# A change to a kernel

A Trainium2 kernel in Tile. Each change is traced through the code before it is run; then its result is given, and at the end why.

## The inputs

From the reference program:

~~~python
kernel_name = 'mk_flamingo_gated_d2_seqx_r8_573f72'
~~~

The reference program's inputs, by name, type and shape:

~~~text
x: float32 [8, 128, 512]
ctx_4096: float32 [8, 128, 512]
mask_BxSxS2_bk0: bool [8, 128, 128]
g_xattn: float32 [2]
g_ffn: float32 [2]
L0_xattn_position_bias: float32 [32, 128, 128]
L0_xattn_ln_weight: float32 [512]
L0_xattn_w_q: float32 [4096, 512]
L0_xattn_w_k: float32 [4096, 512]
L0_xattn_w_v: float32 [4096, 512]
L0_xattn_w_out: float32 [512, 4096]
L0_ffn_qweight: int32 [64, 512]
L0_ffn_qzeros: int32 [4, 64]
L0_ffn_scales: float32 [4, 512]
L0_ffn_bias: float32 [512]
L1_xattn_Wq_w: float32 [512, 512]
L1_xattn_Wq_b: float32 [512]
L1_xattn_Wk_w: float32 [512, 512]
L1_xattn_Wk_b: float32 [512]
L1_xattn_fn_w: float32 [512]
L1_xattn_qn_w: float32 [512]
L1_xattn_kn_w: float32 [512]
L1_ffn_base_W: float32 [512, 512]
L1_ffn_base_b: float32 [512]
L1_ffn_router_W: float32 [15, 512]
L1_ffn_router_b: float32 [15]
L1_ffn_A: float32 [8, 16, 512]
L1_ffn_B: float32 [8, 512, 16]
L1_ffn_expert_map: int32 [15]
~~~

## The kernel

This version passes the check below. Parts that the changes do not touch are left out, as marked.

~~~python
from contextlib import ExitStack, contextmanager
import concourse.bass as bass
import concourse.tile as tile
from concourse import mybir
from concourse.masks import make_identity
from concourse._compat import with_exitstack
F32 = mybir.dt.float32
F32R = mybir.dt.float32r
BF16 = mybir.dt.bfloat16
I32 = mybir.dt.int32
U8 = mybir.dt.uint8
AF = mybir.ActivationFunctionType
ALU = mybir.AluOpType
AX = mybir.AxisListType
P = 128
NB = 8
D = 512
NDC = D // P
H = 32
NP = H // 2
NU = 2 * H
HALF = NB // 2
BY_PAIR = [b for j in range(HALF) for b in (j, j + HALF)]
NR = 15
Q32 = 32
NQ = P // Q32
NE = 8
RANK = 16
MASKED = 1e30
BANKS = {"mm": 3, "sc": 2, "av": 3}
TAGS = {
    "page": 14, "v": 15, "wo": 8, "raw": 7, "kq": 6, "s": 3, "moved": 2, "pT": 2, "bias": 2,
    "pr": 4, "sel": 4,
}
LAG = 3
OUT_LAG = 6
def pipeline(starts):
    starts, running = list(starts), []
    while starts or running:
        if starts:
            running = starts.pop(0)[::-1] + running
        left = []
        for c in running:
            try:
                next(c)
                left.append(c)
            except StopIteration:
                pass
        running = left
@with_exitstack
def kernel_body(
    ctx: ExitStack,
    tc: tile.TileContext,
    x: bass.AP,
    cx: bass.AP,
    ctxT: bass.AP,
    mask: bass.AP,
    g_xattn: bass.AP,
# ... lines 59 to 61 left out
    wq: bass.AP,
    wk: bass.AP,
    wv: bass.AP,
    wo: bass.AP,
# ... lines 66 to 85 left out
):
    ORD = (mybir.EngineType.PE,)
    SC_NAMES = ("k", "h1", "h2", "h3")
    nc = tc.nc
    sb = ctx.enter_context(tc.tile_pool(name="sb", bufs=1))
    small = ctx.enter_context(tc.tile_pool(name="small", bufs=3))
    dram = ctx.enter_context(tc.tile_pool(name="dram", bufs=2, space=bass.MemoryType.DRAM))
    psum = ctx.enter_context(tc.tile_pool(name="psum", bufs=1, space=bass.MemoryType.PSUM))
    def keep(shape, name, dtype=F32):
        return sb.tile(shape, dtype, tag=name, name=name)
    def slot(shape, tag, name, dtype=F32):
        return sb.tile(shape, dtype, tag=tag, name=name, bufs=TAGS[tag])
    def page(shape, name, dtype=F32R):
        return slot(shape, "page", name, dtype)
    def wide_row(tag, name, dtype=F32):
        return slot([P, D], tag, name, dtype)
    def ptile(shape, tag, name):
        return psum.tile(shape, F32, tag=tag, name=name, bufs=BANKS[tag])
    def wide(t):
        return t.bitcast(F32)
    marks = {}
    def mark(name, inst):
        marks[name] = inst.ins
    @contextmanager
    def behind(*names):
        with ExitStack() as stack:
            for name in names:
                stack.enter_context(tc.issue_after(marks[name]))
            yield
    @contextmanager
    def in_order(*engines):
        traced = nc.cur_bb.bb.instructions
        start = len(traced)
        yield
        for engine in engines:
            last = None
            for inst in nc.cur_bb.bb.instructions[start:]:
                if inst.engine == engine:
                    if last is not None:
                        tc.add_manual_dep(
                            inst,
                            last.name,
                            mybir.DependencyInfo(
                                mybir.DependencyClass.NoSync, mybir.DependencyReason.DATA
                            ),
                            reason="in order",
                        )
                    last = inst
    def split(high, low, src, low_engine=None):
        mark("high", nc.scalar.copy(high, src))
        mark("low", (low_engine or nc.vector).tensor_tensor(low, src, wide(high), ALU.subtract))
    def product(out, terms, start=True, stop=True, **more):
        n = len(terms)
        for i, ((lh, ll), (rh, rl)) in enumerate(terms):
            first, last = start and i == 0, stop and i == n - 1
            nc.tensor.matmul(out, lhsT=lh, rhs=rh, start=first, stop=False, **more)
            nc.tensor.matmul(out, lhsT=lh, rhs=rl, start=False, stop=False, **more)
            nc.tensor.matmul(out, lhsT=ll, rhs=rh, start=False, stop=last, **more)
    RIGHT = {"P1": "B11", "P5": "T1", "P6": "T2", "P2": "B21", "P7": "T3", "P4": "T4", "P3": "B22"}
    HK = NDC // 2
    N = HK * P
    def left_parts(a11, a12, a21, a22, more, engine, put):
# ... lines 148 to 164 left out
        yield
    def seven(name, left, right, kept, done, tokens=None):
        shape = [P, HALF * P] if tokens is None else [P, 2, N]
        def times(out, which, start, stop):
            w, t = left[which], right[RIGHT[which]]
            if tokens is None:
                terms = [
                    (
                        (w[:, 0, bass.ts(dc, P)], w[:, 1, bass.ts(dc, P)]),
                        (t[:, 0, dc, :], t[:, 1, dc, :]),
                    )
                    for dc in range(HK)
                ]
                product(out, terms, start, stop, skip_group_check=True)
                return
            for j in range(2):
                cols = bass.ts(2 * tokens + j, P)
                terms = [
                    (
                        (t[:, 0, dc, cols], t[:, 1, dc, cols]),
                        (w[:, 0, bass.ts(dc, N)], w[:, 1, bass.ts(dc, N)]),
                    )
                    for dc in range(HK)
                ]
                product(out[:, j, :], terms, start and j == 0, stop, skip_group_check=True)
        c1 = ptile(shape, "mm", f"c1_{name}")
        times(c1, "P1", True, False)
        c11 = kept(0, 0)
        mark("copy", nc.scalar.copy(c11, c1))
        yield
        c3 = ptile(shape, "av", f"c3_{name}")
        times(c3, "P5", True, False)
        yield
        times(c1, "P6", False, False)
        c12 = kept(0, 1)
        mark("copy", nc.scalar.copy(c12, c1))
        yield
        c2 = ptile(shape, "sc", f"c2_{name}")
        times(c2, "P2", True, True)
        mark("add", nc.vector.tensor_tensor(c11, c2, c11, ALU.add))
        done(0, 0, c11)
        yield
        times(c1, "P7", False, False)
        c22 = kept(1, 1)
        mark("copy", nc.scalar.copy(c22, c1))
        nc.vector.tensor_tensor(c22, c3, c22, ALU.add)
        done(1, 1, c22)
        yield
        times(c1, "P4", False, True)
        c21 = kept(1, 0)
        mark("copy", nc.scalar.copy(c21, c1))
        done(1, 0, c21)
        yield
        times(c3, "P3", False, True)
        nc.vector.tensor_tensor(c12, c3, c12, ALU.add)
        done(0, 1, c12)
        yield
    def run(steps):
        for _ in steps:
            pass
    raws = {}
    def load(key, src, shape=(P, D)):
        t = slot(list(shape), "raw", f"raw_{key}")
        nc.sync.dma_start(out=t, in_=src)
        raws[key] = t
    def load_pair(kind, p):
        if p < NP:
            w = {"wk": wk, "wq": wq}[kind]
            for h in (2 * p, 2 * p + 1):
                load(f"{kind}_{h}", w[:, h])
    LEFT = ("P1", "P5", "P6", "P2", "P7", "P4", "P3")
    def pair_sums(kind, p):
        one, two = (raws.pop(f"{kind}_{h}") for h in (2 * p, 2 * p + 1))
        more = wide_row("raw", f"more_{kind}{p}")
        a11, a12, a21, a22, s1, s2 = (
            t[:, i * N : (i + 1) * N] for t in (one, two, more) for i in range(2)
        )
        nc.vector.tensor_tensor(s1, a21, a22, ALU.add)
        nc.vector.tensor_tensor(s2, s1, a11, ALU.subtract)
        nc.vector.tensor_tensor(a21, a11, a21, ALU.subtract)
        return dict(zip(LEFT, (a11, s1, s2, a12, a21, a22, s1)))
    def pair_parts(kind, p, sums, parts, by_pool=()):
        for which in LEFT:
            t = parts[which] = slot([P, 2, N], "v", f"{kind}{which}_{p}", F32R)
            with behind("copy"):
                split(t[:, 0], t[:, 1], sums[which], nc.gpsimd if which in by_pool else nc.vector)
            if which == "P2":
                nc.vector.tensor_tensor(sums["P3"], sums["P2"], sums["P6"], ALU.subtract)
            yield
    def load_quad(g):
        for i in range(2):
            for j in range(2):
                if g < H // 4:
                    load(f"wv{i}{j}_{g}", wv[:, 2 * g + i, 2 * j : 2 * j + 2])
                else:
                    src = wk1[:, 2 * j : 2 * j + 2, i * N : (i + 1) * N]
                    load(f"wv{i}{j}_{g}", src, (P, 2, N))
    quads = {}
    def quad_parts(g):
        blocks = [raws.pop(f"wv{i}{j}_{g}") for i in range(2) for j in range(2)]
        if g == H // 4:
            for n, t in enumerate(blocks):
                factor = fnw_p[:, n % 2 * 2 : n % 2 * 2 + 2].unsqueeze(2).to_broadcast([P, 2, N])
                nc.gpsimd.tensor_tensor(t, t, factor, ALU.mult)
            blocks = [t.rearrange("p a n -> p (a n)") for t in blocks]
        more = wide_row("raw", f"more_wv{g}")
        parts = quads[g] = {}
        pages = []
        def put(which, src):
            if len(parts) % 2 == 0:
                pages.append(page([P, 2, 2, D], f"wv{which}_{g}"))
            t = pages[-1][:, len(parts) % 2]
            by_vector = g < 2 and len(parts) % 2
            split(t[:, 0], t[:, 1], src, nc.vector if by_vector else nc.gpsimd)
            parts[which] = t
        yield from left_parts(*blocks, more, nc.vector if g < 2 else nc.gpsimd, put)
    wos = {}
    def load_wo(h):
        if h < H:
            load(f"wo_{h}", wo[:, h])
    def split_wo(h):
        t = raws.pop(f"wo_{h}")
        high, low = (wide_row("wo", f"wo_{n}{h}", F32R) for n in "hl")
        split(high, low, t, nc.gpsimd)
        wos[h] = high, low
    biases = {}
    def load_bias(g):
        if g < NP:
            t = slot([P, 2, P], "bias", f"bias_{g}")
            nc.sync.dma_start(out=t, in_=pbias[:, g * 2 : (g + 1) * 2])
            biases[g] = t
    load_pair("wk", 0)
    cx_raw = {}
    for half, dcs in ((0, (0, 1)), (1, (0, 1, 2, 3)), (0, (2, 3))):
        for dc in dcs:
            t = wide_row("wo", f"cxraw{half}{dc}")
            nc.sync.dma_start(out=t, in_=ctxT[:, dc, half * HALF * P : (half + 1) * HALF * P])
            cx_raw[half, dc] = t
    load_pair("wk", 1)
    lnw = wide_row("pT", "lnw")
    nc.sync.dma_start(out=lnw, in_=ln_w.partition_broadcast(P))
    xs = [keep([P, D], f"x{b}") for b in range(NB)]
    for b in BY_PAIR:
        nc.sync.dma_start(out=xs[b], in_=x[b])
    gates_in = keep([P, 4], "gates_in")
    nc.sync.dma_start(out=gates_in[:, 0:2], in_=g_xattn.partition_broadcast(P))
    nc.sync.dma_start(out=gates_in[:, 2:4], in_=g_ffn.partition_broadcast(P))
    mask_u8 = slot([P, NB, P], "moved", "mask_u8", U8)
    nc.sync.dma_start(out=mask_u8, in_=mask.rearrange("b q k -> q b k"))
    load_bias(0)
    ident = keep([P, P], "ident")
    make_identity(nc, ident)
    neghalf = keep([P, NB], "neghalf")
    nc.gpsimd.memset(neghalf, -0.5)
    tg = keep([P, 4], "tg")
    nc.scalar.activation(tg, gates_in, AF.Tanh)
    tgx0, tgx1, tgf0, tgf1 = (tg[:, i : i + 1] for i in range(4))
    def inverse_root(dst, ss, eps):
        nc.gpsimd.tensor_scalar(ss, ss, 1.0 / D, eps, ALU.mult, ALU.add)
        rsqrt(dst, ss)
    def rsqrt(dst, src):
        mark(
            "root", nc.gpsimd.tensor_tensor(dst, src, neghalf[:, : src.shape[1]], ALU.pow)
        )
    def over_free(w, n=P):
        return w.unsqueeze(2).to_broadcast([P, NDC, n])
    stats = keep([P, NB, 8], "stats")
    def normed(b):
        nc.vector.bn_stats(stats[:, b, 2:8], xs[b])
        nc.vector.bn_aggr(stats[:, b, 0:2], stats[:, b, 2:8])
        mean, var, r12 = (stats[:, b, i : i + 1] for i in range(3))
        nc.gpsimd.tensor_scalar(r12, var, 1.0 + 1e-5, 1e-10, ALU.mult, ALU.add)
        rsqrt(r12, r12)
        xq_b = wide_row("wo", f"xq_{b}")
        nc.vector.scalar_tensor_tensor(xq_b, xs[b], mean, lnw, ALU.subtract, ALU.mult)
        mark("xq", nc.scalar.activation(xq_b, xq_b, AF.Copy, scale=r12))
        return xq_b
    def right_pages(name):
        return {n: page([P, 2, HK, HALF * P], f"{name}{n}") for n in RIGHT.values()}
    def context_operands():
        ops = right_pages("cx")
        ops["B12"] = page([P, 2, HK, HALF * P], "cxB12")
        blocks = {
            n: [cx_raw.pop((half, 2 * inner + i)) for i in range(HK)]
            for n, half, inner in (("B11", 0, 0), ("B12", 1, 0), ("B21", 0, 1), ("B22", 1, 1))
        }
        def put(n, i, src):
            o = ops[n]
            split(o[:, 0, i, :], o[:, 1, i, :], src, (nc.gpsimd, nc.vector)[i])
        for n, pair in blocks.items():
            for i, t in enumerate(pair):
                put(n, i, t)
        yield ops
        b11, b12, b21, b22 = blocks.values()
        for n, dst, one, two in (
            ("T1", b11, b12, b11), ("T2", b11, b22, b11), ("T3", b12, b22, b12), ("T4", b21, b21, b11)
        ):
            for i in range(HK):
                nc.vector.tensor_tensor(dst[i], one[i], two[i], ALU.subtract)
                put(n, i, dst[i])
        yield ops
    def query_operands():
        ops = right_pages("xq")
        for j in range(HALF):
            rows = [normed(j), normed(j + HALF)]
            blocks = []
            for half in range(2):
                tp = ptile([P, NDC, P], ("av", "sc")[half], f"tpx_{j}_{half}")
                for dc in range(NDC):
                    nc.tensor.transpose(tp[:, dc, :], rows[half][:, bass.ts(dc, P)], ident)
                blocks += [tp[:, :HK], tp[:, HK:]]
            b11, b21, b12, b22 = blocks
            cols = bass.ts(j, P)
            def high(n, src):
                nc.scalar.copy(ops[n][:, 0, :, cols], src)
            def low(n, src, engine):
                o = ops[n]
                engine.tensor_tensor(o[:, 1, :, cols], src, wide(o[:, 0, :, cols]), ALU.subtract)
            def put(n, src):
                high(n, src)
                low(n, src, nc.gpsimd)
            def block(name):
                return slot([P, HK, P], "wo", f"x{name}_{j}")
# ... lines 388 to 390 left out
            for n, src in straight:
                high(n, src)
            nc.vector.tensor_tensor(t1, b12, first, ALU.subtract)
            nc.vector.tensor_tensor(t2, b22, t1, ALU.subtract)
            nc.vector.tensor_tensor(t4, b21, t2, ALU.subtract)
            for n, src in straight:
                low(n, src, nc.vector)
            yield
            nc.gpsimd.tensor_tensor(t3, t2, first, ALU.subtract)
            put("T1", t1)
            put("T2", t2)
# ... lines 402 to 405 left out
    stored = {
        (kind, p): dram.tile(
            [P, 4, HALF * P], F32, tag=f"{kind}{p}", name=f"{kind}_{p}", bufs=1
        )
        for kind in ("keys", "queries")
        for p in range(NP)
    }
    def project(kind, p, left, right):
        def kept(i, half):
            return slot([P, HALF * P], "kq", f"{kind}{i}{half}_{p}")
        def done(i, half, t):
            nc.sync.dma_start(out=stored[kind, p][:, 2 * i + half], in_=t)
        return seven(f"{kind[0]}{p}", left, right, kept, done)
    def project_plainly(kind, p, left, right):
        banks = {}
        for inner in range(2):
            for half in range(2):
                for i in range(2):
                    if inner == 0:
                        tag = ("mm", "av")[half]
                        banks[i, half] = ptile([P, HALF * P], tag, f"c{i}{half}_{kind[0]}{p}")
                    w, t = left[i], right[f"B{inner + 1}{half + 1}"]
                    terms = [
                        (
                            tuple(part[:, bass.ts(2 * inner + dc, P)] for part in w),
                            (t[:, 0, dc, :], t[:, 1, dc, :]),
                        )
                        for dc in range(HK)
                    ]
                    product(banks[i, half], terms, inner == 0, inner == 1)
        for (i, half), c in banks.items():
            t = slot([P, HALF * P], "kq", f"{kind}{i}{half}_{p}")
            mark("copy", nc.scalar.copy(t, c))
            nc.sync.dma_start(out=stored[kind, p][:, 2 * i + half], in_=t)
    fetched = {}
    def fetch(u):
        if u < NU:
            p, r = divmod(u, 4)
            half, i = divmod(r, 2)
            for kind in ("queries", "keys"):
                t = slot([P, HALF * P], "kq" if u > 2 else "wo", f"{kind[0]}_{u}")
                nc.sync.dma_start(out=t, in_=stored[kind, p][:, 2 * i + half])
                fetched[kind, u] = t
    def residual(i):
        bs = slice(2 * i, 2 * i + 2)
        mean, var = stats[:, bs, 0], stats[:, bs, 1]
        r, m = stats[:, bs, 3], stats[:, bs, 4]
        nc.gpsimd.tensor_scalar_add(r, var, 1e-5)
        rsqrt(r, r)
        nc.vector.tensor_scalar(r, r, tgx0, None, ALU.mult)
        nc.vector.scalar_tensor_tensor(m, mean, -1.0, r, ALU.mult, ALU.mult)
        nc.vector.tensor_scalar_add(r, r, 1.0)
        for b in range(2 * i, 2 * i + 2):
            nc.scalar.activation(
                xs[b], xs[b], AF.Identity, bias=stats[:, b, 4:5], scale=stats[:, b, 3:4]
            )
    def by_block(t):
        return t.rearrange("p b (n k) -> p n b k", k=Q32)
    mneg = keep([P, 2, NQ, HALF, Q32], "mneg", BF16)
    anykey = keep([P, NB], "anykey")
    masked = keep([P, 1], "masked")
    nc.gpsimd.memset(masked, -MASKED)
    def prep_mask():
        for half in range(2):
            bs = slice(half * HALF, (half + 1) * HALF)
            nc.scalar.activation(
                mneg[:, half], by_block(mask_u8[:, bs]), AF.Identity, scale=MASKED, bias=masked
            )
        nc.vector.tensor_reduce(anykey, mask_u8, AX.X, ALU.max)
    values_of, attns, probs = {}, {}, {}
    def value_steps(g, jj):
        def kept(n, half):
            return slot([P, 2, N], "v", f"v{n}{half}{jj}_{g}")
        def done(n, half, t):
            values_of[2 * g + n, half, jj] = t
        return seven(f"v{g}{jj}", quads[g], of_context, kept, done, jj)
    def where(u):
        p, r = divmod(u, 4)
        half, i = divmod(r, 2)
        return 2 * p + i, half
    def add_masks(u):
        h, half = where(u)
        s = slot([P, NQ, HALF, Q32], "s", f"s_{u}")
        bias = biases[h // 2][:, h % 2, :].rearrange("p (n k) -> p n k", k=Q32)
        with behind(*(f"norm{u - 2}",) * (u > 1)):
            nc.gpsimd.tensor_tensor(
                s, mneg[:, half], bias.unsqueeze(2).to_broadcast([P, NQ, HALF, Q32]), ALU.add
            )
        return s
    def scores(u, s):
        _, half = where(u)
        q, k = fetched.pop(("queries", u)), fetched.pop(("keys", u))
        bs = slice(half * HALF, (half + 1) * HALF)
        ps = ptile([P, HALF, P], "sc", f"sc_{u}")
        for j in range(HALF):
            cols = bass.ts(j, P)
            nc.tensor.matmul(ps[:, j, :], lhsT=q[:, cols], rhs=k[:, cols], start=True, stop=True)
        nc.vector.tensor_tensor(s, by_block(ps), s, ALU.add)
        nm = small.tile([P, HALF], F32, tag="nm", name=f"nm_{u}")
        mark(
            "max",
            nc.vector.tensor_reduce(
                nm, s.rearrange("p n b k -> p b n k"), AX.XY, ALU.max, negate=True
            ),
        )
        if u > 1:
            with behind("max"):
                transpose_probs(u - 2)
        sm = small.tile([P, HALF], F32, tag="sm", name=f"sm_{u}")
        for j in range(HALF):
            one = s[:, :, j, :]
            e = nc.scalar.activation(
                one, one, AF.Exp, bias=nm[:, j : j + 1], accum_out=sm[:, j : j + 1]
            )
        mark("exp", e)
        rs = small.tile([P, HALF], F32, tag="rs", name=f"rs_{u}")
        nc.vector.reciprocal(rs, sm)
        mark("rs", nc.vector.tensor_tensor(rs, rs, anykey[:, bs], ALU.mult))
        factors = rs.unsqueeze(1).unsqueeze(3).to_broadcast([P, NQ, HALF, Q32])
        mark(f"norm{u}", nc.gpsimd.tensor_tensor(s, s, factors, ALU.mult))
        probs[u] = s
    def store_probs(u):
        s = probs.pop(u)
        through = dram.tile([P, NQ, HALF * Q32], F32, tag="through", name=f"through_{u}")
        mark("through", nc.sync.dma_start(out=through, in_=s.rearrange("p n b k -> p n (b k)")))
        probs[u] = through
    def move_probs(u):
        moved = slot([P, NQ, HALF, Q32], "moved", f"moved_{u}")
        blocks = probs[u].rearrange("(i q) n f -> n q i f", q=Q32)
        for j in range(NQ):
            nc.sync.dma_start(
                out=moved[bass.ts(j, Q32)].rearrange("p i b k -> p i (b k)"), in_=blocks[j]
            )
        probs[u] = moved
    def transpose_probs(u):
        t = slot([P, HALF, P], "pT", f"pT_{u}")
        nc.vector.transpose(by_block(t), probs[u])
        probs[u] = t
    def attend(u):
        h, half = where(u)
        p, i = divmod(h, 2)
        pT = probs.pop(u)
        if i == 0:
            attns[p, half] = page([P, 2, 2, HALF, P], f"a_{p}_{half}")
        a = attns[p, half][:, i]
        ah, al = a[:, 0], a[:, 1]
        cols = bass.ts(i, P)
        av = ptile([P, HALF, P], "av", f"av_{u}")
        for b in range(HALF):
            v = values_of[p, half, b // 2][:, b % 2, :]
            nc.tensor.matmul(av[:, b, :], lhsT=v[:, cols], rhs=pT[:, b, :], start=True, stop=True)
        mark("a", nc.scalar.copy(ah, av))
        mark("al", nc.vector.tensor_tensor(al, av, wide(ah), ALU.subtract))
    cols_all = keep([P, NB, 60], "cols")
    places = {}
    def col(name, b, n=1):
        if name not in places:
            places[name] = sum(m for _, m in places.values()), n
        at, n = places[name]
        assert at + n <= 60
        return cols_all[:, b, at : at + n]
    def add_to_x(b, ps, factor, then=None):
        out = {} if then is None else {"accum_out": col(f"sum{then}", b)}
        mark(
            "x", nc.vector.scalar_tensor_tensor(xs[b], ps, factor, xs[b], ALU.mult, ALU.add, **out)
        )
    def project_out(p, b):
        half, j = divmod(b, HALF)
        ps = ptile([P, D], "mm", f"pso_{p}_{b}")
        product(
            ps,
            [
                (tuple(attns[p, half][:, i, part, j, :] for part in range(2)), wos[2 * p + i])
                for i in range(2)
            ],
        )
        add_to_x(b, ps, tgx0, "h1" if p == NP - 1 else None)
    rcs = keep([P, NB], "rcs")
    fnw_p, knw, qnw = (keep([P, NDC], n) for n in ("fnw_p", "knw", "qnw"))
    for t, src in ((fnw_p, fn_wp), (knw, kn_wp), (qnw, qn_wp)):
        nc.sync.dma_start(out=t, in_=src)
    def put_away(name, shape):
        return dram.tile(shape, F32, tag=name, name=name, bufs=1)
    NS = (D + NR + 1) // 2
    ffn_kept = [put_away(f"w_ffn{i}", [P, 2, 2, D]) for i in range(2)]
    wq1_kept = [put_away(f"w_q1{i}", [P, 2, 2, D]) for i in range(2)]
    lora_kept = put_away("w_lora", [P, 2, 2, D])
    fn_kept = [put_away(f"w_fn{i}", [P, 2, 2, D]) for i in range(NB // 2)]
    bw_kept = put_away("w_base", [P, NDC * 2 * 2, NS])
    def put_parts(dst, name, src, low_engine=None):
        high, low = (wide_row("wo", f"{name}_{n}", F32R) for n in "hl")
        split(high, low, src, low_engine or nc.gpsimd)
        for i, t in enumerate((high, low)):
            nc.sync.dma_start(out=dst[:, i], in_=wide(t))
    def early():
        fnw = wide_row("pT", "fnw")
        nc.sync.dma_start(out=fnw, in_=fn_w.partition_broadcast(P))
        rw_f = slot([P, NDC, NR + 1], "pT", "rw_f")
        nc.gpsimd.memset(rw_f, 0.0)
        nc.sync.dma_start(out=rw_f[:, :, :NR], in_=router_w)
        def query(dc, t):
            put_parts(wq1_kept[dc // 2][:, dc % 2], f"wq1{dc}", t)
        def base(dc, t):
            high, low = (wide_row("wo", f"bw{dc}_{n}", F32R) for n in "hl")
            split(high, low, t, nc.gpsimd)
            rows = small.tile([P, 2, NR + 1], F32R, tag="rw", name=f"rw{dc}", bufs=1)
            split(rows[:, 0], rows[:, 1], rw_f[:, dc, :])
            for i, t in enumerate((high, low)):
                nc.sync.dma_start(out=bw_kept[:, 4 * dc + i], in_=wide(t)[:, :NS])
                nc.sync.dma_start(out=bw_kept[:, 4 * dc + 2 + i, : D - NS], in_=wide(t)[:, NS:])
                nc.sync.dma_start(out=bw_kept[:, 4 * dc + 2 + i, D - NS :], in_=wide(rows)[:, i])
        def lora(i, t):
            put_parts(lora_kept[:, i], f"lora{i}", t)
        def weigh(b, t):
            r = rcs[:, b : b + 1]
            nc.scalar.activation(wide_row("s", f"junk_cx{b}"), t, AF.Square, accum_out=r)
            nc.vector.tensor_scalar(r, r, 1.0 / D, 1e-6, ALU.mult, ALU.add)
            rsqrt(r, r)
            nc.gpsimd.tensor_tensor(t, t, fnw, ALU.mult)
        def context(b, t):
            put_parts(fn_kept[b // 2][:, b % 2], f"fn{b}", t, nc.vector)
        items = [(query, dc, wq1[:, dc, :]) for dc in range(NDC)]
        items += [(base, dc, base_w[:, dc, :]) for dc in range(NDC)]
        items += [(lora, 0, lora_a.rearrange("p dc r -> p (dc r)")), (lora, 1, lora_b)]
        items += [(context, b, cx[b]) for b in range(NB)]
        loaded = []
        for n in range(len(items) + 3):
            if n < len(items):
                t = wide_row("wo", f"early{n}")
                nc.sync.dma_start(out=t, in_=items[n][2])
                loaded.append(t)
            with later():
                if n > 2:
                    items[n - 3][0](items[n - 3][1], loaded[n - 3])
                if 1 < n < len(items) + 2 and items[n - 2][0] is context:
                    weigh(items[n - 2][1], loaded[n - 2])
            yield
        qw = wide_row("moved", "qw", I32)
        sc = wide_row("s", "scl")
        qz = slot([P, 64], "pT", "qz", I32)
        for half in range(2):
            nc.sync.dma_start(out=qw[bass.ts(half, 64), :], in_=qweight)
            for g in range(4):
                rows = bass.ds(half * 64 + g * 16, 16)
                nc.sync.dma_start(out=qz[rows, :], in_=qzeros[g].partition_broadcast(16))
                nc.sync.dma_start(out=sc[rows, :], in_=scales[g].partition_broadcast(16))
        yield
        zi = slot([P, 64, 8], "wo", "zi", I32)
        for j in range(8):
            nc.vector.tensor_scalar(
                zi[:, :, j], qz, 4 * j, 15, ALU.logical_shift_right, ALU.bitwise_and
            )
        zf = wide_row("s", "zf")
        nc.vector.tensor_scalar_add(zf, zi.rearrange("p c j -> p (c j)"), 1.0)
        w = None
        for jj in range(NDC + 1):
            yield
            with later():
                if w is not None:
                    put_parts(ffn_kept[(jj - 1) // 2][:, (jj - 1) % 2], f"ffn{jj - 1}", w)
                if jj < NDC:
                    wi = wide_row("wo", f"wi_{jj}", I32)
                    for half in range(2):
                        rows = bass.ts(half, 64)
                        nc.vector.tensor_scalar(
                            wi[rows, :],
                            qw[rows, :],
                            4 * (4 * half + jj),
                            15,
# ... lines 675 to 681 left out
    BY_POOL = ("P1", "P2", "P4")
    BEFORE = NP - 2
    order = [("keys", p) for p in range(BEFORE)] + [("queries", p) for p in range(NP)]
    order += [("keys", p) for p in range(BEFORE, NP)]
    def whole_pair(p):
        both = []
        for h in range(2 * p, 2 * p + 2):
            high, low = (wide_row("v", f"wk_{n}{h}", F32R) for n in "hl")
            split(high, low, raws.pop(f"wk_{h}"))
            both.append((high, low))
        return both
    PLAIN = 2
    def later():
        return behind(*(n for n in ("copy", "add") if n in marks))
    left = whole_pair(0)
    making = context_operands()
    of_context = next(making)
    of_rows = query_operands()
    extra = early()
    sums, before = None, iter(())
    def sums_of(n):
        if n < len(order):
            k, q = order[n]
            return pair_sums("w" + k[0], q)
    rows = []
    def keys_and_queries():
        nonlocal left, sums, before
        for n, (kind, p) in enumerate(order):
            if n + 2 < len(order):
                k, q = order[n + 2]
                load_pair("w" + k[0], q)
            if n < PLAIN:
                if n + 1 == PLAIN:
                    following = {}
                    run(pair_parts("wk", n + 1, sums_of(n + 1), following))
                    sums = sums_of(n + 2)
                project_plainly(kind, p, left, of_context)
                left = following if n + 1 == PLAIN else whole_pair(p + 1)
                if n == 0:
                    next(making)
                continue
            following, casts = {}, iter(())
            if n + 1 < len(order):
                k, q = order[n + 1]
                casts = pair_parts("w" + k[0], q, sums, following, BY_POOL if n < BEFORE else ())
            now = project(kind, p, left, of_context if kind == "keys" else rows[-1])
            left = following
            for which in (now, now, before, now, before, now, now):
                next(which, None)
                next(casts, None)
            before = now
            sums = sums_of(n + 2)
            if n == 3:
                with later():
                    prep_mask()
            if n < BEFORE:
                rows.append(next(of_rows))
            if n in (14, 16, 18, 20):
                with later():
                    residual((n - 14) // 2)
            if n >= BEFORE - 1:
                for _ in range(2 - n % 2):
                    next(extra, None)
        run(before)
    with in_order(*ORD):
        keys_and_queries()
    run(extra)
    load_quad(0)
    run(quad_parts(0))
    for u in range(3):
        fetch(u)
    load_wo(0)
    def all_values():
        for g in range(H // 4 + 1):
            more = g < H // 4
            if more:
                load_quad(g + 1)
            yield from value_steps(g, 0)
            following = quad_parts(g + 1) if more else iter(())
            for n, _ in enumerate(value_steps(g, 1)):
                if n % 2 or n == 6:
                    next(following, None)
                    next(following, None)
                yield
    value_work = all_values()
    made = 0
    def make_values(n):
        nonlocal made
        while made < n:
            next(value_work, None)
            made += 1
    def loads(u):
        p, r = divmod(u, 4)
        for n in {1: (3, 4), 2: (5,)}.get(u, (u + 2,) if u > 3 else ()):
            fetch(n)
        if r == 3:
            load_bias(p + 1)
        if r in (0, 1):
            load_wo(2 * p + r)
    def unit(u):
        p, r = divmod(u, 4)
        n = 2 * (u - OUT_LAG)
        goal = 14 + int(1.74 * (u - 2)) if u > 2 else 0
        if n >= 0:
            project_out(*divmod(n, NB))
        make_values((made + goal + 1) // 2)
        if n >= 0:
            project_out(*divmod(n + 1, NB))
        make_values(goal)
        s = add_masks(u)
        if u >= LAG:
            attend(u - LAG)
        scores(u, s)
        store_probs(u)
        with behind("through"):
            loads(u + 1)
        move_probs(u)
        if r in (2, 3):
            with behind("exp"):
                split_wo(2 * p + r - 2)
    make_values(7)
# ... lines 803 to 805 left out
    make_values(14)
    for u in range(2, NU):
        unit(u)
    def load_row(name, src):
        t = wide_row("kq", name)
        nc.sync.dma_start(out=t, in_=src.partition_broadcast(P))
        return t
    def load_small(shape, name, src, dtype=F32):
        t = keep(shape, name, dtype)
        nc.sync.dma_start(out=t, in_=src)
        return t
    bk = load_row("bk", bk1)
# ... lines 818 to 820 left out
    def load_page(name, kept):
        t = page([P, 2, 2, D], name)
        nc.sync.dma_start(out=wide(t), in_=kept)
        return [(t[:, i, 0], t[:, i, 1]) for i in range(2)]
# ... lines 825 to 828 left out
    def transposed(b, name, src):
        tag = "sc" if b % 2 and name in SC_NAMES else "av"
        tp = ptile([P, NDC, P], tag, f"tp{name}_{b}")
        for dc in range(NDC):
            nc.tensor.transpose(tp[:, dc, :], src[:, bass.ts(dc, P)], ident)
        return tp
    def work(b, name, tag, shape=(P, D), dtype=F32):
        return slot(list(shape), tag, f"{name}_{b}", dtype)
    def parts_of(b, name, src):
        t = work(b, name, "page", (P, NDC, 2, P), F32R)
        split(t[:, :, 0, :], t[:, :, 1, :], src)
        return t
# ... lines 841 to 844 left out
        src, dst = xs[b], t
# ... lines 846 to 848 left out
        nc.scalar.activation(dst, src, AF.Identity, bias=negm)
# ... lines 850 to 864 left out
    def add_row(b, row):
        for n in range(2):
            cols = bass.ts(n, D // 2)
            nc.gpsimd.tensor_tensor(xs[b][:, cols], xs[b][:, cols], row[:, cols], ALU.add)
    def dense(b, name, hT, ws):
        ps = ptile([P, D], "mm", f"ps{name}_{b}")
        product(ps, [((hT[:, dc, 0, :], hT[:, dc, 1, :]), ws[dc]) for dc in range(NDC)])
        return ps
    def inverse_rms(b, name, src):
        junk = work(b, f"junk{name}", "raw")
        ss = col(f"ss{name}", b)
        mark("rms", nc.scalar.activation(junk, src, AF.Square, accum_out=ss))
        r = col(f"ir{name}", b)
        inverse_root(r, ss, 1e-6)
        return r
    kTs = [page([P, NDC, HALF, P], f"kT{i}", F32) for i in range(2)]
    fns = {}
    def keys(b):
        half, j = divmod(b, HALF)
        k = work(b, "k", "v")
# ... lines 885 to 903 left out
    def values(b):
        if b % 2 == 0:
            fns[b], fns[b + 1] = load_page(f"fn{b}", fn_kept[b // 2])
    def ffn0(b):
        hT, _, rg = yield from layernorm(b, "h1", tgf0)
        with behind("root"):
            add_row(b, bias0)
        ps = dense(b, "f0", hT, w_ffn)
        add_to_x(b, ps, rg, "h2")
        with behind("x"):
            values(b)
        yield
    def xattn1(b):
        half, j = divmod(b, HALF)
        hT, rh, _ = yield from layernorm(b, "h2")
# ... lines 919 to 928 left out
        sc = ptile([P, P], "sc", f"s1_{b}")
# ... lines 930 to 949 left out
        tp = ptile([P, P], "av", f"tpp1_{b}")
# ... lines 951 to 958 left out
        av = ptile([P, D], "mm", f"av1_{b}")
# ... lines 960 to 963 left out
    def ffn1(b):
# ... lines 965 to 967 left out
        def base(i):
            ps = ptile([P, NS], "mm", f"o{i}_{b}")
            product(
                ps,
                [
                    (
                        (hT[:, dc, 0, :], hT[:, dc, 1, :]),
                        bw[dc, i],
                    )
                    for dc in range(NDC)
                ],
            )
            cols = slice(i * NS, min(D, (i + 1) * NS))
            n = cols.stop - cols.start
            nc.vector.scalar_tensor_tensor(
                o[:, cols], ps[:, :n], rg, o[:, cols], ALU.mult, ALU.add
            )
            return ps
# ... lines 986 to 988 left out
        p, left = pr[:, 0, :], pr[:, 1, :]
# ... lines 990 to 1005 left out
        hp = ptile([P, 2, P], "sc", f"la_{b}")
# ... lines 1007 to 1021 left out
        tp = ptile([P, P], "av", f"tps_{b}")
# ... lines 1023 to 1026 left out
        def weigh():
            we = ptile([P, P], "av", f"we_{b}")
            nc.tensor.matmul(we, lhsT=onehot, rhs=selT, start=True, stop=True)
            nc.vector.scalar_tensor_tensor(hw, we, 2.0, hw, ALU.mult, ALU.mult)
            split(hws[:, 0, :], hws[:, 1, :], hw)
            base(0)
        weighing[b] = weigh
# ... lines 1034 to 1036 left out
        yield
        ps = ptile([P, D], "mm", f"lb_{b}")
        product(ps, [((hws[:, 0, :], hws[:, 1, :]), lora[1])])
        nc.vector.scalar_tensor_tensor(o, ps, tgf1, o, ALU.mult, ALU.add)
        nc.sync.dma_start(out=out[b], in_=o)
        yield
    w_ffn = sum((load_page(f"wf{i}", ffn_kept[i]) for i in range(2)), [])
    wq1_p, bw, lora = [], {}, []
    rb = keep([P, NR], "rb")
    onehot = slot([P, NE * RANK], "bias", "onehot")[:NR]
    def query_weights():
        for i in range(2):
            wq1_p.extend(load_page(f"wq1{i}", wq1_kept[i]))
        yield
    def ffn1_weights():
        per = 7
        for i in range(0, NDC * 4, per):
            n = min(per, NDC * 4 - i)
            t = page([P, per, NS], f"bw{i}")
            nc.sync.dma_start(out=wide(t)[:, :n], in_=bw_kept[:, i : i + n])
            for c in range(i, i + n):
                bw.setdefault((c // 4, c // 2 % 2), []).append(t[:, c - i])
        lora.extend(load_page("lora", lora_kept))
        nc.sync.dma_start(out=rb, in_=router_b.partition_broadcast(P))
        em_i = load_small([NR, 1], "em_i", expert_map.unsqueeze(1), I32)
        em_f = keep([NR, 1], "em_f")
        nc.vector.tensor_copy(em_f, em_i)
        e_i = work(0, "e_i", "v", (P, NE, RANK), I32)[:NR]
        nc.gpsimd.iota(e_i, pattern=[[1, NE], [0, RANK]], base=0, channel_multiplier=0)
        nc.vector.tensor_copy(onehot, e_i.rearrange("n e r -> n (e r)"))
        nc.vector.tensor_scalar(onehot, onehot, em_f, None, ALU.is_equal)
        yield
    def ending():
        outs = iter(range(2 * (NU - OUT_LAG), NP * NB))
        def project(n):
            for _ in range(n):
                project_out(*divmod(next(outs), NB))
        project(4)
        attend(NU - 3)
        project(1)
        yield
        project(3)
        with behind("x"):
            transpose_probs(NU - 2)
        make_values(14 * (H // 4 + 1) - 3)
        attend(NU - 2)
        yield
        make_values(14 * (H // 4 + 1))
        transpose_probs(NU - 1)
        yield
        attend(NU - 1)
        project(4)
        yield
    key, ffn, att, last = ([s(b) for b in range(NB)] for s in (keys, ffn0, xattn1, ffn1))
    starts = [[ending()], ffn[:1], ffn[1:2], ffn[2:3], [ffn[3], key[0]]]
    starts += [[ffn[b], key[b - 3]] for b in range(4, NB)]
    starts += [[att[0], key[5]], [att[1], key[6]], [att[2], key[7]]] + [[c] for c in att[3:] + last]
    starts[6].append(query_weights())
    starts[12].append(ffn1_weights())
    with in_order(*ORD):
        pipeline(starts)
def kernel(**inputs):
    import numpy as _np
    import concourse.bacc as _bacc
    import concourse.tile as _tile
    from concourse import mybir as _mybir
    from concourse.bass_utils import run_bass_kernel_spmd as _run
    a = {k: _np.asarray(v) for k, v in inputs.items()}
    def rows(w):
        return w.T.reshape(NDC, P, -1).transpose(1, 0, 2)
    def heads(w, n):
        return w.reshape(n, -1, NDC, P).transpose(3, 0, 2, 1)
    def column(v):
        return v.reshape(NDC, P).T
# ... lines 1111 to 1146 left out
    for name, v in laid.items():
        v = _np.ascontiguousarray(v)
        arrays[f"in_{name}_dram"] = v
        args.append(
            nc.dram_tensor(
# ... lines 1152 to 1154 left out
    args.append(nc.dram_tensor("out_0_dram", (NB, P, D), F32, kind="ExternalOutput").ap())
# ... lines 1156 to 1160 left out
~~~

## The check

Each version is built for the chip and then run in the instruction-level simulator with its race detector on. The run must end, and the outputs must be finite and agree with the reference within bounds. A version can fail by a data race, a semaphore race, a deadlock, NaN or inf, wrong values, a read of memory that it has not written, or a refusal by the build. The simulator fills memory that was never written with NaN and refuses most reads of bytes that still belong to an earlier tile. Tile gives a tile its slot at its first write; tiles of one tag take their slots in the order in which the code first writes them, while other ready work may be reordered; a deadlock over slots is found when the kernel is built.

## Change 1, to the kernel above

~~~diff
--- before.py
+++ after.py
@@ -32,8 +32,10 @@
     "page": 14, "v": 15, "wo": 8, "raw": 7, "kq": 6, "s": 3, "moved": 2, "pT": 2, "bias": 2,
     "pr": 4, "sel": 4,
 }
-LAG = 3
+LAG = 4
 OUT_LAG = 6
+FIRST = 6
+WARMING = 7
 def pipeline(starts):
     starts, running = list(starts), []
     while starts or running:
@@ -225,7 +227,7 @@
     raws = {}
     def load(key, src, shape=(P, D)):
         t = slot(list(shape), "raw", f"raw_{key}")
-        nc.sync.dma_start(out=t, in_=src)
+        mark("load", nc.sync.dma_start(out=t, in_=src))
         raws[key] = t
     def load_pair(kind, p):
         if p < NP:
@@ -293,13 +295,15 @@
             t = slot([P, 2, P], "bias", f"bias_{g}")
             nc.sync.dma_start(out=t, in_=pbias[:, g * 2 : (g + 1) * 2])
             biases[g] = t
-    load_pair("wk", 0)
     cx_raw = {}
-    for half, dcs in ((0, (0, 1)), (1, (0, 1, 2, 3)), (0, (2, 3))):
-        for dc in dcs:
-            t = wide_row("wo", f"cxraw{half}{dc}")
-            nc.sync.dma_start(out=t, in_=ctxT[:, dc, half * HALF * P : (half + 1) * HALF * P])
-            cx_raw[half, dc] = t
+    for inner in range(2):
+        for half in range(2):
+            if inner == 0:
+                load(f"wk_{half}", wk[:, half])
+            for dc in range(inner * HK, inner * HK + HK):
+                t = wide_row("wo", f"cxraw{half}{dc}")
+                nc.sync.dma_start(out=t, in_=ctxT[:, dc, half * HALF * P : (half + 1) * HALF * P])
+                cx_raw[half, dc] = t
     load_pair("wk", 1)
     lnw = wide_row("pT", "lnw")
     nc.sync.dma_start(out=lnw, in_=ln_w.partition_broadcast(P))
@@ -314,6 +318,9 @@
     load_bias(0)
     ident = keep([P, P], "ident")
     make_identity(nc, ident)
+    idle = ptile([P, P], "av", "idle")
+    for _ in range(WARMING):
+        nc.tensor.matmul(idle, lhsT=ident, rhs=ident, start=True, stop=True)
     neghalf = keep([P, NB], "neghalf")
     nc.gpsimd.memset(neghalf, -0.5)
     tg = keep([P, 4], "tg")
@@ -350,7 +357,8 @@
         }
         def put(n, i, src):
             o = ops[n]
-            split(o[:, 0, i, :], o[:, 1, i, :], src, (nc.gpsimd, nc.vector)[i])
+            by_pool = i == 0 and n != "B11"
+            split(o[:, 0, i, :], o[:, 1, i, :], src, nc.gpsimd if by_pool else nc.vector)
         for n, pair in blocks.items():
             for i, t in enumerate(pair):
                 put(n, i, t)
@@ -414,7 +422,8 @@
         def kept(i, half):
             return slot([P, HALF * P], "kq", f"{kind}{i}{half}_{p}")
         def done(i, half, t):
-            nc.sync.dma_start(out=stored[kind, p][:, 2 * i + half], in_=t)
+            with behind("load"):
+                nc.sync.dma_start(out=stored[kind, p][:, 2 * i + half], in_=t)
         return seven(f"{kind[0]}{p}", left, right, kept, done)
     def project_plainly(kind, p, left, right):
         banks = {}
@@ -442,8 +451,13 @@
         if u < NU:
             p, r = divmod(u, 4)
             half, i = divmod(r, 2)
-            for kind in ("queries", "keys"):
-                t = slot([P, HALF * P], "kq" if u > 2 else "wo", f"{kind[0]}_{u}")
+            if u < FIRST and u % 2 == 0:
+                fetched["page"] = page([P, 2, 2, D], f"first_{u}", F32)
+            for n, kind in enumerate(("queries", "keys")):
+                if u < FIRST:
+                    t = fetched["page"][:, u % 2, n, :]
+                else:
+                    t = slot([P, HALF * P], "kq", f"{kind[0]}_{u}")
                 nc.sync.dma_start(out=t, in_=stored[kind, p][:, 2 * i + half])
                 fetched[kind, u] = t
     def residual(i):
@@ -508,9 +522,9 @@
                 nm, s.rearrange("p n b k -> p b n k"), AX.XY, ALU.max, negate=True
             ),
         )
-        if u > 1:
+        if u > 2:
             with behind("max"):
-                transpose_probs(u - 2)
+                transpose_probs(u - 3)
         sm = small.tile([P, HALF], F32, tag="sm", name=f"sm_{u}")
         for j in range(HALF):
             one = s[:, :, j, :]
@@ -591,7 +605,7 @@
     wq1_kept = [put_away(f"w_q1{i}", [P, 2, 2, D]) for i in range(2)]
     lora_kept = put_away("w_lora", [P, 2, 2, D])
     fn_kept = [put_away(f"w_fn{i}", [P, 2, 2, D]) for i in range(NB // 2)]
-    bw_kept = put_away("w_base", [P, NDC * 2 * 2, NS])
+    bw_kept = put_away("w_base", [P, NDC, 2, 2 * NS])
     def put_parts(dst, name, src, low_engine=None):
         high, low = (wide_row("wo", f"{name}_{n}", F32R) for n in "hl")
         split(high, low, src, low_engine or nc.gpsimd)
@@ -603,17 +617,14 @@
         rw_f = slot([P, NDC, NR + 1], "pT", "rw_f")
         nc.gpsimd.memset(rw_f, 0.0)
         nc.sync.dma_start(out=rw_f[:, :, :NR], in_=router_w)
+        rows = small.tile([P, NDC, 2, NR + 1], F32R, tag="rw", name="rw", bufs=1)
+        with later():
+            split(rows[:, :, 0], rows[:, :, 1], rw_f)
+        nc.sync.dma_start(out=bw_kept[:, :, :, D:], in_=wide(rows))
         def query(dc, t):
             put_parts(wq1_kept[dc // 2][:, dc % 2], f"wq1{dc}", t)
         def base(dc, t):
-            high, low = (wide_row("wo", f"bw{dc}_{n}", F32R) for n in "hl")
-            split(high, low, t, nc.gpsimd)
-            rows = small.tile([P, 2, NR + 1], F32R, tag="rw", name=f"rw{dc}", bufs=1)
-            split(rows[:, 0], rows[:, 1], rw_f[:, dc, :])
-            for i, t in enumerate((high, low)):
-                nc.sync.dma_start(out=bw_kept[:, 4 * dc + i], in_=wide(t)[:, :NS])
-                nc.sync.dma_start(out=bw_kept[:, 4 * dc + 2 + i, : D - NS], in_=wide(t)[:, NS:])
-                nc.sync.dma_start(out=bw_kept[:, 4 * dc + 2 + i, D - NS :], in_=wide(rows)[:, i])
+            put_parts(bw_kept[:, dc, :, :D], f"bw{dc}", t)
         def lora(i, t):
             put_parts(lora_kept[:, i], f"lora{i}", t)
         def weigh(b, t):
@@ -645,10 +656,11 @@
         qz = slot([P, 64], "pT", "qz", I32)
         for half in range(2):
             nc.sync.dma_start(out=qw[bass.ts(half, 64), :], in_=qweight)
-            for g in range(4):
-                rows = bass.ds(half * 64 + g * 16, 16)
-                nc.sync.dma_start(out=qz[rows, :], in_=qzeros[g].partition_broadcast(16))
-                nc.sync.dma_start(out=sc[rows, :], in_=scales[g].partition_broadcast(16))
+            for t, src in ((qz, qzeros), (sc, scales)):
+                nc.sync.dma_start(
+                    out=t[bass.ts(half, 64), :],
+                    in_=src.unsqueeze(1).to_broadcast([4, 16, src.shape[1]]),
+                )
         yield
         zi = slot([P, 64, 8], "wo", "zi", I32)
         for j in range(8):
@@ -706,11 +718,10 @@
     rows = []
     def keys_and_queries():
         nonlocal left, sums, before
-        for n, (kind, p) in enumerate(order):
-            if n + 2 < len(order):
-                k, q = order[n + 2]
-                load_pair("w" + k[0], q)
+        for n, (kind, p) in enumerate(order[:-1]):
             if n < PLAIN:
+                if n + 2 < len(order):
+                    load_pair("w" + order[n + 2][0][0], order[n + 2][1])
                 if n + 1 == PLAIN:
                     following = {}
                     run(pair_parts("wk", n + 1, sums_of(n + 1), following))
@@ -720,15 +731,19 @@
                 if n == 0:
                     next(making)
                 continue
-            following, casts = {}, iter(())
-            if n + 1 < len(order):
-                k, q = order[n + 1]
-                casts = pair_parts("w" + k[0], q, sums, following, BY_POOL if n < BEFORE else ())
+            following = {}
+            k, q = order[n + 1]
+            casts = pair_parts("w" + k[0], q, sums, following, BY_POOL if n < BEFORE else ())
             now = project(kind, p, left, of_context if kind == "keys" else rows[-1])
             left = following
-            for which in (now, now, before, now, before, now, now):
+            for i, which in enumerate((now, now, before, now, before, now, now)):
                 next(which, None)
                 next(casts, None)
+                if i == 0:
+                    if n + 2 < len(order):
+                        load_pair("w" + order[n + 2][0][0], order[n + 2][1])
+                    else:
+                        load_quad(0)
             before = now
             sums = sums_of(n + 2)
             if n == 3:
@@ -742,15 +757,15 @@
             if n >= BEFORE - 1:
                 for _ in range(2 - n % 2):
                     next(extra, None)
+        for u in range(FIRST):
+            fetch(u)
         run(before)
+        run(extra)
+        run(quad_parts(0))
     with in_order(*ORD):
         keys_and_queries()
-    run(extra)
-    load_quad(0)
-    run(quad_parts(0))
-    for u in range(3):
-        fetch(u)
     load_wo(0)
+    last_keys = project(*order[-1], left, of_context)
     def all_values():
         for g in range(H // 4 + 1):
             more = g < H // 4
@@ -772,8 +787,10 @@
             made += 1
     def loads(u):
         p, r = divmod(u, 4)
-        for n in {1: (3, 4), 2: (5,)}.get(u, (u + 2,) if u > 3 else ()):
-            fetch(n)
+        if u > FIRST:
+            fetch(u + 2)
+        elif FIRST - 4 < u < FIRST:
+            fetch(u + 3)
         if r == 3:
             load_bias(p + 1)
         if r in (0, 1):
@@ -781,16 +798,18 @@
     def unit(u):
         p, r = divmod(u, 4)
         n = 2 * (u - OUT_LAG)
-        goal = 14 + int(1.74 * (u - 2)) if u > 2 else 0
+        goal = 14 + int(1.74 * (u - 3)) if u > 3 else 0
         if n >= 0:
             project_out(*divmod(n, NB))
         make_values((made + goal + 1) // 2)
+        if u >= LAG:
+            attend(u - LAG)
         if n >= 0:
             project_out(*divmod(n + 1, NB))
         make_values(goal)
         s = add_masks(u)
-        if u >= LAG:
-            attend(u - LAG)
+        for _ in range({0: 2, 1: 2, 2: 1, 3: 1, 4: 1}.get(u, 0)):
+            next(last_keys)
         scores(u, s)
         store_probs(u)
         with behind("through"):
@@ -1049,13 +1068,11 @@
             wq1_p.extend(load_page(f"wq1{i}", wq1_kept[i]))
         yield
     def ffn1_weights():
-        per = 7
-        for i in range(0, NDC * 4, per):
-            n = min(per, NDC * 4 - i)
-            t = page([P, per, NS], f"bw{i}")
-            nc.sync.dma_start(out=wide(t)[:, :n], in_=bw_kept[:, i : i + n])
-            for c in range(i, i + n):
-                bw.setdefault((c // 4, c // 2 % 2), []).append(t[:, c - i])
+        for dc in range(NDC):
+            t = page([P, 2, 2, NS], f"bw{dc}")
+            nc.sync.dma_start(out=wide(t).rearrange("p a h n -> p a (h n)"), in_=bw_kept[:, dc])
+            for half in range(2):
+                bw[dc, half] = [t[:, part, half] for part in range(2)]
         lora.extend(load_page("lora", lora_kept))
         nc.sync.dma_start(out=rb, in_=router_b.partition_broadcast(P))
         em_i = load_small([NR, 1], "em_i", expert_map.unsqueeze(1), I32)
@@ -1071,7 +1088,11 @@
         def project(n):
             for _ in range(n):
                 project_out(*divmod(next(outs), NB))
-        project(4)
+        project(2)
+        attend(NU - 4)
+        with behind("x"):
+            transpose_probs(NU - 3)
+        project(2)
         attend(NU - 3)
         project(1)
         yield
~~~

### Trace

1. Hunks in order.
- LAG becomes 4; FIRST and WARMING are new.
- `load` marks its DMA.
- The `cxraw` and `wk_0`/`wk_1` loads are reordered (tags wo, raw).
- Seven matmuls write an `av` tile `idle`.
- Context lows change engine.
- Stores in `project` go behind "load".
- `fetch` for u<6 uses three `page` tiles.
- The probability transpose lags by 3.
- `bw_kept` becomes [P,4,2,528]; `rows` is split once.
- qzeros/scales use one broadcast DMA per half.
- Loads move inside the projection loop, and keys 15 becomes `last_keys`.
- `loads` and `unit` are rescheduled.
- bw takes four pages.
- `ending` gains attend(60) and transpose(61).

2. Start. `wk_0` and `wk_1` are loaded before `whole_pair(0)` pops them. The eight `cxraw` tiles fill the eight wo slots, as before. `make_identity(nc, ident)` precedes the matmuls that read ident. The F32 output is 512 B in one bank, every matmul has start=True, and nobody reads the result. The queue order of TensorE covers write after write. The changed lows still land in SBUF. This closes.

3. Does the store behind "load" make a cycle? In trip n, `load_pair` follows the first step and cast, so the stores of `before` and `now` wait for loads traced earlier. Raw: pair n+1 holds 3, pair n+2 takes 2, then `more` takes 1, which is 6 of 7. Pair n's tiles were cast in trip n-1. At n=30, `load_quad(0)` takes 4 beside pair 31's 3, exactly 7. `more_wv0` comes after the seven `next(casts)` calls, so those three are free. Later, quad 1's 4, its `more`, wo_0 and wo_1 make 7. All these edges point backwards.

4. bw layout. NS=(512+15+1)//2=264, so 2*NS=528=512+16. `put_parts(bw_kept[:, dc, :, :D]...)` writes columns 0..511, and `bw_kept[:, :, :, D:]` takes [P,4,2,16] from `rows` of the same shape. The load splits 528 as (h n). Half 1 holds weight columns 264..511 and then 16 router columns, as before. `bw[dc, half]` is the [high, low] pair that `product` unpacks. `rows` grows from 128 to 512 bytes, which is small.

5. Broadcast. Destination [64,cols], source [4,16,cols], so row g*16+i gets `qzeros[g]`, the old mapping. Are unequal ranks accepted? `wv[:, 2 * g + i, 2 * j : 2 * j + 2]` has a dimension of 2 before its columns and already goes into a (P,D) tile. The destination keeps its partitions in dim 0; only the DRAM source has the extra dimension, so the Trainium skill's warning (DMA page) about partition steps in later dimensions is not met. The repeated side is the source, which that page allows.

6. Pages before the units. Seven cx operands stay live, and xq's seven end with queries 15, whose last steps are traced in trip 30. Then first_0, first_2, first_4 and quad 0's four pages give 7+3+4=14, the limit. If the left-out `left_parts` emits in `LEFT` order, quad 1's first page is written after P1 and P5 of its last use. first_0 frees at scores(1), first_2 at scores(3), first_4 at scores(5). a_0_0 is first written in unit 4 and a_0_1 in unit 6. This fits.

7. Fetches. Units 2, 3, 4 call loads(3), (4), (5), giving u=6, 7, 8. loads(6) fetches none, and loads(7) gives 9. No u is missed. kq tag order is c11, c12, c22, q6, k6, c21, q7, k7, q8, k8. Unit 4's seventh `last_keys` step stores c12 before u=8 is fetched, leaving 6 tiles. u=9 comes after scores(6). Six slots suffice.

8. last_keys. Its counts are 2+2+1+1+1=7 steps. Lines 803 to 805, presumably units 0 and 1, are left out. Its v parts hold 7 and value group 0 takes 8, which is 15. Group 1's first tile is written in unit 4 (goal 15), when at most P3 remains beside the 8. PSUM: one mm and one av for it, the same for the values, and the third av for attend(0). Keys 15 is read only from u=60. Nothing overflows.

9. Are values ready for the earlier attend? Unit 12: made=27, goal=29, so 28 steps are made first; attend(8) needs step 25. Unit 38: goal(37)=73, and attend(34) needs 70. Unit 60: 111 are already made in unit 59, and attend(56) needs 109. Unit 62: attend(58) needs 112, with 114 made by unit 61. These close.

10. `moved` has 2 slots. move_probs(u) now finds moved_(u-1) and moved_(u-2) untransposed, because transpose_probs(u-2) is traced in scores(u+1). Does that deadlock? The transpose waits for max(u+1), hence for s_(u+1), mneg, bias and fetched(u+1). s_(u+1) reuses s_(u-2), released by its store. Nothing on that path needs moved_u, and other ready work may pass the blocked DMA. For u=5: transpose(3) sits in scores(6), and u=6 was fetched in unit 2. The wait costs time and makes no cycle.

11. pT has 2 slots. scores(u) writes pT_(u-3) after attend(u-4) in the same unit, and pT_(u-5) was read in unit u-1. Ending: attend 60, transpose 61, attend 61, transpose 62, attend 62, transpose 63, attend 63. Projections are 2+2+1+3+4=12, covering 116..127. Number 120 (pair 15, half 0) comes after attend(61). Order holds.

12. Output projection. Unit 6 projects pair 0 half 0, attended in units 4 and 5. Unit 8 projects half 1, attended in units 6 and 7. Good.

13. Late pages. At start 12 `ffn1_weights` takes 4+1 pages, one more than before. kT 2, wq1 2, fn up to 4 and these 5 make 13, leaving one for a hidden hT of xattn1. The PE order is fixed there, so a hidden second page held across stages could block. xattn1 and layernorm are partly left out, so the printed lines show no cycle and this remains the open risk.

14. Weighing. No printed line shows a race, a missing writer or an illegal operand. The riskiest new access is moved_u, written while two predecessors live; it is closed by `transpose_probs(u - 3)` in the next unit, which does not depend on it. The remaining doubt is a build-time slot deadlock over moved or the late pages. A pass is forecast.

Verdict before the run: it passes the check (chance of passing: 73 in 100).

### Result

The version passed the check. It also gave the right result on a Trainium2 chip.

## Why change 1 passed

A near version read memory that it had not written, or went out of bounds:

~~~text
RuntimeError: Attempt to read data for sbuf tensor cols_169 (id: 37) accessed memory that's uninitialized
~~~

From that version to this one:

~~~diff
--- before.py
+++ after.py
@@ -1095,6 +1095,7 @@
         project(2)
         attend(NU - 3)
-        yield
-        project(4)
+        project(1)
+        yield
+        project(3)
         with behind("x"):
             transpose_probs(NU - 2)
~~~

`ending()` must finish output projection 120 before its first `yield`. Its iterator starts at 2*(64-6)=116. Number 120 is `project_out(15, 0)`, the only call that writes `col("sumh1", 0)` through `accum_out` in `add_to_x`.

`pipeline` puts newly started coroutines ahead of the running ones. In round 2 `ffn[0]` therefore runs before the second part of `ending()`. This version does 2+2+1=5 projections first, 116 to 120, and `attend(NU - 4)` and `attend(NU - 3)` supply both heads of pair 15, half 0.

The near version stopped at 2+2=4, number 119. `ffn0(0)` with "h1" was then traced before the writer of its sum, and Tile can order a read only behind writes already traced. The message names `cols_169`, the tile behind `col`. The body of `layernorm` is left out and the message gives no column, so the exact read is likely, not shown.

The kernel before the change had the same protection: `project(4)`, then `project(1)`, then `yield`. Later rounds hold too: 121 to 123 are traced in round 2, before `ffn[1]` in round 3, and 124 to 127 in round 4, before `ffn[4]` in round 6.

The rule comes from the code's tracing order; the message confirms the missing write.

The trace in hindsight. The forecast was right. Step 11 came nearest: it counted 2+2+1+3+4=12 projections and put number 120 after `attend(61)`. It never set 120 against the first `yield` and the start of `ffn[0]`, so the risk that broke the near version was left unclosed.

Step 8 guessed the left-out lines with "presumably units 0 and 1", step 6 assumed the order in `left_parts`, and step 13 rested on left-out parts of `xattn1` and `layernorm`. The passing build settles the doubts about a slot deadlock over `moved` and the late pages. The reported chip run also gave the right result.

To carry over. When work is regrouped around a `yield` in interleaved coroutines, number the items done before each `yield` and check that every value a newly started coroutine reads has its writer traced by then. A correct total and a correct order inside one coroutine do not show this.
